# Router logits of x taken from spare score rows through the attention matmul; context layout, xnT placement and last-batch residual reworked

A Trainium2 kernel in raw Bass, reviewed for correctness before it was run.

## The reference

~~~python
import numpy as np
import jax
import jax.numpy as jnp
def _softmax(x, axis=-1):
    return jax.nn.softmax(x, axis=axis)
def _gelu(x):
    return jax.nn.gelu(x, approximate=True)
def _silu(x):
    return jax.nn.silu(x)
def _sigmoid(x):
    return jax.nn.sigmoid(x)
def _layernorm(x, axis=-1, eps=1e-05):
    m = jnp.mean(x, axis=axis, keepdims=True)
    v = jnp.var(x, axis=axis, keepdims=True)
    return (x - m) / jnp.sqrt(v + eps)
def _scatter_add(tgt, idx, src, axis=0):
    return tgt.at[idx].add(src)
def _segment_sum(src, seg, n):
    return jax.ops.segment_sum(src, seg, n)
kernel_name = 'mk_flamingo_gated_d1_seqx_r4_17a505'
def setup_inputs(seed: int=0):
    np.random.seed(seed)
    _w = jnp.asarray
    def _rec_inputs():
        import jax
        import jax.numpy as jnp
        _rk = jax.random.key(seed)
        x = 7.22e-05 + 1 * jax.random.normal(jax.random.fold_in(_rk, 1), (8, 112, 256), jnp.float32)
        _lenS = 112 - jax.random.randint(jax.random.fold_in(_rk, 7), (8,), 0, max(1, 112 // 4) + 1, jnp.int32)
        _lenS2 = 375 - jax.random.randint(jax.random.fold_in(_rk, 8), (8,), 0, max(1, 375 // 4) + 1, jnp.int32)
        _ctx_1024P = jax.random.normal(jax.random.fold_in(_rk, 11), (8, 16, 256), jnp.float32)
        _ctx_1024c = jax.random.dirichlet(jax.random.fold_in(_rk, 511), 0.3 * jnp.ones((16,), jnp.float32), (8, 375))
        _ctx_1024t = jnp.einsum('bsk,bkd->bsd', _ctx_1024c, _ctx_1024P)
        _ctx_1024t = _ctx_1024t * jax.lax.rsqrt(jnp.mean(jnp.square(_ctx_1024t)) + 1e-12) * 0.953939
        ctx_1024 = -4.77421e-07 + 0.031248 * (_ctx_1024t + 0.3 * jax.random.normal(jax.random.fold_in(_rk, 611), (8, 375, 256), jnp.float32))
        _g = jax.random.normal(jax.random.fold_in(_rk, 9001), (2, 1), jnp.float32)
        _g = jnp.sign(_g) * jnp.maximum(jnp.abs(_g), 1.0) + (_g == 0) * 1.0
        g_xattn = _g[0]
        g_ffn = _g[1]
        return (x, ctx_1024, g_xattn, g_ffn)
    x, ctx_1024, g_xattn, g_ffn = _rec_inputs()
    def _L0_xattn_setup():
        import jax, jax.numpy as jnp
        import numpy as np
        E, T, H, F = (8, 256, 256, 1024)
        key = jax.random.key(seed)
        k1, k2, k3 = jax.random.split(key, 3)
        x = jax.random.normal(k1, (E, T, H), dtype=jnp.float32)
        w1 = jax.random.normal(k2, (E, F, H), dtype=jnp.float32) * (1.0 / np.sqrt(H))
        w2 = jax.random.normal(k3, (E, F, H), dtype=jnp.float32) * (1.0 / np.sqrt(F))
        return {'x': x, 'w1': w1, 'w2': w2}
    _L0_xattn_all = _L0_xattn_setup()
    _L0_xattn_in = {k: v for k, v in _L0_xattn_all.items() if k in ()}
    del _L0_xattn_all
    def _L0_ffn_setup():
        import jax, jax.numpy as jnp
        import numpy as np
        B, S, D, H, E = (4, 512, 256, 1024, 8)
        key = jax.random.key(seed)
        ks = jax.random.split(key, 8)
        s_d = 1.0 / np.sqrt(D)
        s_h = 1.0 / np.sqrt(H)
        return {'x': jax.random.normal(ks[0], (B, S, D), dtype=jnp.float32), 'gate_w': jax.random.uniform(ks[1], (E, D), jnp.float32, -s_d, s_d), 'gate_b': jax.random.uniform(ks[2], (E,), jnp.float32, -s_d, s_d), 'w1': jax.random.uniform(ks[3], (E, H, D), jnp.float32, -s_d, s_d), 'b1': jax.random.uniform(ks[4], (E, H), jnp.float32, -s_d, s_d), 'w2': jax.random.uniform(ks[5], (E, D, H), jnp.float32, -s_h, s_h), 'b2': jax.random.uniform(ks[6], (E, D), jnp.float32, -s_h, s_h)}
    _L0_ffn_all = _L0_ffn_setup()
    _L0_ffn_in = {k: v for k, v in _L0_ffn_all.items() if k in ('gate_w', 'gate_b', 'w1', 'b1', 'w2', 'b2')}
    del _L0_ffn_all
    return {'x': x, 'ctx_1024': ctx_1024, 'g_xattn': g_xattn, 'g_ffn': g_ffn, 'L0_ffn_gate_w': _L0_ffn_in['gate_w'], 'L0_ffn_gate_b': _L0_ffn_in['gate_b'], 'L0_ffn_w1': _L0_ffn_in['w1'], 'L0_ffn_b1': _L0_ffn_in['b1'], 'L0_ffn_w2': _L0_ffn_in['w2'], 'L0_ffn_b2': _L0_ffn_in['b2']}
def reference(x, ctx_1024, g_xattn, g_ffn, L0_ffn_gate_w, L0_ffn_gate_b, L0_ffn_w1, L0_ffn_b1, L0_ffn_w2, L0_ffn_b2):
    import jax
    import jax.numpy as jnp
    def _L0_xattn_ref(x, w1, w2):
        import jax, jax.numpy as jnp
        import numpy as np
        E, T, H, F = (8, 256, 256, 1024)
        h = jnp.einsum('eth,efh->etf', x, w1)
        g = jax.nn.gelu(h, approximate=True)
        out = jnp.einsum('etf,efh->eth', g, w2)
        return out
    def _L0_ffn_ref(x, gate_w, gate_b, w1, b1, w2, b2):
        import jax, jax.numpy as jnp
        import numpy as np
        B, S, D, H, E = (4, 512, 256, 1024, 8)
        b, s, d = x.shape
        xf = x.reshape(-1, d)
        logits = xf @ gate_w.T + gate_b
        top1 = jnp.argmax(logits, axis=-1)
        out = jnp.zeros_like(xf)
        n_experts = w1.shape[0]
        for e in range(n_experts):
            h = jax.nn.relu(xf @ w1[e].T + b1[e])
            y = h @ w2[e].T + b2[e]
            out = out + jnp.where((top1 == e)[:, None], y, jnp.zeros((), y.dtype))
        return out.reshape(b, s, d)
    x = x + jnp.tanh(g_xattn[0]) * _L0_xattn_ref(_layernorm(x, axis=-1), ctx_1024, ctx_1024)
    x = x + jnp.tanh(g_ffn[0]) * _L0_ffn_ref(_layernorm(x, axis=-1), L0_ffn_gate_w, L0_ffn_gate_b, L0_ffn_w1, L0_ffn_b1, L0_ffn_w2, L0_ffn_b2)
    return x
_drawn_inputs = setup_inputs
def setup_inputs(seed=0):
    import zlib
    import numpy as np
    out = dict(_drawn_inputs(seed))
    spreads = {}
    factors = {'L0_ffn_b1': 5.832, 'L0_ffn_b2': 4.603}
    for name, (base, spread) in spreads.items():
        noise = np.random.default_rng([zlib.crc32(name.encode()), seed]).standard_normal(out[name].shape)
        drawn = base * np.exp(spread * noise) if base else spread * noise
        out[name] = jnp.asarray(drawn.astype(out[name].dtype))
    for name, factor in factors.items():
        out[name] = (out[name] * factor).astype(out[name].dtype)
    return out
~~~

## The kernel before

This version passed the check below.

Parts that the change does not touch are left out, as marked.

~~~python
from contextlib import ExitStack
import concourse.bass as bass
from concourse import mybir
P = 128
ALU = mybir.AluOpType
ACT = mybir.ActivationFunctionType
AX_X = mybir.AxisListType.X
F32 = mybir.dt.float32
BF16 = mybir.dt.bfloat16
F16 = mybir.dt.float16
I32 = mybir.dt.int32
U32 = mybir.dt.uint32
EPS = 1e-5
B, S, D = 8, 112, 256
CTX = 375
E, H = 8, 1024
TOKENS = B * S
KD, KH = D // P, H // P
CC, CR = 3, CTX // 3
DL = D + E
CW = KD * CTX + CC * DL
ROW = D + 4
MEAN, VAR, RSTD, VEPS, X0 = 0, 1, 2, 3, 4
RAW = X0 + D
SL = S + E
CHUNKS = TOKENS // P
WARM = 10
AHEAD = 4
EARLY = 3
HEAD = 2
C = E + 1
BLOCKS = C
MAX_OVER = CHUNKS - 1
SLOTS = MAX_OVER * C
SMALL = KD * E + E + E * KH + 2
LEAST = -3.4e38
NOWHERE = 65536.0
def gated_cross_attention_moe(nc, x, x_rest, ctx_pair, ctx, small, w1t, w2t, b2, out):
    x2_dram = nc.dram_tensor("x2_rows", (TOKENS, ROW), F32, kind="Internal").ap()
    with ExitStack() as stack:
        def sb(name, shape, dt=F32):
            return stack.enter_context(nc.sbuf_tensor(name, shape, dt))
        def ps(name, shape):
            return stack.enter_context(nc.psum_tensor(name, shape, F32))
        def sem(name):
            return stack.enter_context(nc.semaphore(name))
        w1 = sb("w1", [P, E, KD * H])
        w2 = sb("w2", [P, E, KH * D])
        b2b = sb("b2b", [P, E * D])
        smalls = sb("smalls", [P, SMALL])
        gw, gb = smalls[:, 0:KD * E], smalls[:, KD * E:(KD + 1) * E]
        b1, gates = smalls[:, (KD + 1) * E:SMALL - 2], smalls[:, SMALL - 2:SMALL]
        tg = sb("tg", [P, 2])
        region = sb("region", [P, B * CW])
        cxs = region[:, :].rearrange("p (b n) -> p b n", b=B)
        pair_T, pair = region[:, 0:HEAD * KD * CTX], region[:, HEAD * KD * CTX:HEAD * CW]
        hid = region[:, 0:2 * H].rearrange("p (q n) -> p q n", q=2)
        hidT = region[:, 2 * H:4 * H].rearrange("p (q k n) -> p q k n", q=2, k=KH)
        xg = region[:, 4 * H:4 * H + (BLOCKS + 2) * ROW].rearrange("p (j n) -> p j n", j=BLOCKS + 2)
        xgn = region[:, 7 * H:7 * H + 2 * D].rearrange("p (q n) -> p q n", q=2)
        xgT = region[:, 7 * H + 2 * D:7 * H + 4 * D].rearrange("p (q n) -> p q n", q=2)
        xn2 = w2[:, E - 1, 0:EARLY * D].rearrange("p (b n) -> p b n", b=EARLY)
        gel = w1[:, E - 1, 0:2 * CC * S].rearrange("p (q n) -> p q n", q=2)
        pick_x = w1[:, E - 1, H:H + EARLY * P].rearrange("p (b n) -> p b n", b=EARLY)
        xn = w1[:, E - 2, 0:B * D].rearrange("p (b n) -> p b n", b=B)
        x2 = sb("x2", [P, B, ROW + E])
        xnT = sb("xnT", [P, 2, KD * SL])
        g_mean = sb("g_mean", [P, P])
        still = sb("still", [P, P])
        gw_sum = sb("gw_sum", [P, E])
        pick_r0 = sb("pick_r0", [P, B, P], F16)
        pick_e0 = sb("pick_e0", [P, B, C], F16)
        stats = sb("stats", [P, 6])
        stats2 = sb("stats2", [P, 6])
        mv = sb("mv", [P, B, 5])
        power = sb("power", [P, 1])
# ... lines 77 to 127 left out
        xg0_ps = [banks[2], banks[0]]
        at_ps = banks[3:5]
        gm_ps = banks[7]
        sc_ps = [banks[1], banks[5]]
        tok0_ps, tok_ps = banks[0], banks[1]
        cnt_ps = tok_ps[:, 2 * SLOTS:2 * SLOTS + C]
        h_ps = banks[0:2]
        hT_ps = banks[2:6]
        y_ps, xgT_ps = banks[6], banks[7]
        y_over_ps = banks[7]
        def ranks(b):
            return {3: banks[6], 6: banks[1], B - 1: banks[6]}.get(b, rk_ps)
        def context_T(b):
            if b < HEAD:
                return pair_T[:, b * KD * CTX:(b + 1) * KD * CTX]
            return cxs[:, b, 0:KD * CTX]
        def context_rows(b):
            if b < HEAD:
                return pair[:, b * CC * DL:(b + 1) * CC * DL]
            return cxs[:, b, KD * CTX:CW]
        x_in = [sem("x_in0"), sem("x_in1"), sem("x_in2")]
        small_in, b2_in = sem("small_in"), [sem("b2_in0"), sem("b2_in1")]
        pair_T_in, pair_in = sem("pair_T_in"), sem("pair_in")
        cx_in = [sem(f"cx_in{b}") for b in range(HEAD, B)]
        w1_in = [sem(f"w1_in{e}") for e in range(E)]
        w2_in = [sem(f"w2_in{e}") for e in range(E)]
        pool_step = sem("pool_step")
        ident_ok, gmean_ok, consts_ok = sem("ident_ok"), sem("gmean_ok"), sem("consts_ok")
        still_ok, gw_sum_ok = sem("still_ok"), sem("gw_sum_ok")
        tg_ok, veps_ok = sem("tg_ok"), sem("veps_ok")
        s1_ok, stats_ok, rstd_ok, xn_ok = sem("s1_ok"), sem("stats_ok"), sem("rstd_ok"), sem("xn_ok")
        xnT_done, xnT_ok = sem("xnT_done"), sem("xnT_ok")
        sc_done, gel_ok = sem("sc_done"), sem("gel_ok")
        at_done, x2_ok = sem("at_done"), sem("x2_ok")
        s2_ok, stats2_ok, rstd2_ok, xn2_ok = sem("s2_ok"), sem("stats2_ok"), sem("rstd2_ok"), sem("xn2_ok")
        gm_done, gwc_ok = sem("gm_done"), sem("gwc_ok")
        cg_ok, lg_done, xl_ok = sem("cg_ok"), sem("lg_done"), sem("xl_ok")
        x2_stored = sem("x2_stored")
        dve_step = sem("dve_step")
        lg_ok, mx_ok, cand_ok = sem("lg_ok"), sem("mx_ok"), sem("cand_ok")
        first_ok, oh_ok, is_e0_ok, empty0_ok = sem("first_ok"), sem("oh_ok"), sem("is_e0_ok"), sem("empty0_ok")
        rk_done, rank_read, rank_ok = sem("rk_done"), sem("rank_read"), sem("rank_ok")
        pick_x_ok, picks0_ok, placed = sem("pick_x_ok"), sem("picks0_ok"), sem("placed")
        pick_last_ok, place_last_ok, cnt_done = sem("pick_last_ok"), sem("place_last_ok"), sem("cnt_done")
        cum_ok = sem("cum_ok")
        std_ok, half_done, half_ok = sem("std_ok"), sem("half_done"), sem("half_ok")
# ... lines 174 to 189 left out
        @block.sync
        def _(sp):
            def load_expert(e):
                sp.dma_start(w1[:, e, :], w1t[e]).then_inc(w1_in[e], 16)
                sp.dma_start(w2[:, e, :], w2t[e]).then_inc(w2_in[e], 16)
            def load_x(b):
                return sp.dma_start(x2[0:S, b, X0:RAW], x[b * S:(b + 1) * S])
            for b in range(HEAD):
                load_x(b).then_inc(x_in[b], 16)
            sp.dma_start(pair_T, ctx_pair[:, 0:HEAD * KD * CTX]).then_inc(pair_T_in, 16)
            sp.dma_start(x2[0:S, HEAD:B, :], x_rest).then_inc(x_in[HEAD], 16)
            sp.dma_start(pair, ctx_pair[:, HEAD * KD * CTX:HEAD * CW]).then_inc(pair_in, 16)
            for b in range(HEAD, B):
                sp.dma_start(cxs[:, b, :], ctx[b - HEAD]).then_inc(cx_in[b - HEAD], 16)
            load_expert(0)
            sp.dma_start(b2b[:, 0:D], b2[0:D].partition_broadcast(P)).then_inc(b2_in[0], 16)
            load_expert(1)
            sp.wait_ge(xnT_done, B)
            sp.wait_ge(xgT_done, 1)
            sp.wait_ge(first_in[1], 16)
            sp.wait_ge(xg_in[0], 16)
            load_expert(2)
            sp.dma_start(b2b[:, D:E * D], b2[D:E * D].partition_broadcast(P)).then_inc(b2_in[1], 16)
            for e in range(3, E):
                load_expert(e)
        @block.gpsimd
        def _(pool):
# ... lines 217 to 225 left out
            def inverse_std(v):
                pool.tensor_tensor(v[:, 3:4], v[:, 1:2], eps[0:S, :], ALU.add).then_inc(veps_ok, 1)
                veps[0] += 1
                pool.wait_ge(veps_ok, veps[0])
                return pool.tensor_tensor(v[:, 2:3], v[:, 3:4], power[0:S, :], ALU.pow)
            def of_x(b):
                pool.wait_ge(stats_ok, b + 1)
                inverse_std(mv[0:S, b, :]).then_inc(rstd_ok, 1)
            def std_of_x(b):
                pool.wait_ge(rstd_ok, b + 1)
                pool.tensor_tensor(mv[0:S, b, 4:5], mv[0:S, b, 3:4], mv[0:S, b, 2:3], ALU.mult).then_inc(std_ok, 1)
            def of_x2(b):
                pool.wait_ge(stats2_ok, b + 1)
                inverse_std(x2[0:S, b, MEAN:X0]).then_inc(rstd2_ok, 1)
            def pick(b, group):
                pool.wait_ge(rank_ok, group)
                pool.tensor_scalar(pick_r0[0:S, b, :], iota_r[0:S, :], rank[0:S, b:b + 1], None,
                                   ALU.is_equal).then_inc(picks0_ok, 1)
            def place():
                n = B - 1
                pool.wait_ge(oh_ok, 5)
                pool.tensor_tensor(pick_e0[0:S, 0:n, :], oh[0:S, 0:n, :],
                                   idw[0:S, 0:n].unsqueeze(2).to_broadcast([S, n, C]), ALU.mult).then_inc(placed, 1)
            def running_count(b):
                pool.wait_ge(oh_ok, max(1, b - 2))
                if b >= 2:
                    pool.wait_ge(cum_ok, b - 1)
                pool.tensor_tensor(cum[0:S, b, :], cum[0:S, b - 1, :], oh[0:S, b - 1, :], ALU.add).then_inc(cum_ok, 1)
            for b in range(2):
                of_x(b)
# ... lines 256 to 340 left out
            for j in range(BLOCKS):
                pool.wait_ge(o_ok, j + 1)
                scatter(xg[:, j, X0:ROW], to_row0[:, j:j + 1]).then_inc(out_done[0], 16)
            def over_scatter(m):
                with pool.If(n_over > m):
                    q = (m + 1) % 2
                    pool.wait_ge(o_ok, BLOCKS + 1 + m)
                    scatter(xg[:, BLOCKS + q, X0:ROW], to_over[:, q:q + 1]).then_inc(out_done[1], 16)
                    pool.wait_ge(out_done[1], 16 * (m + 1))
                    if m + 2 < MAX_OVER:
# ... lines 351 to 358 left out
        def _(act):
            act.dma_start(smalls[:], small).then_inc(small_in, 16)
            act.wait_ge(ident_ok, 1)
            act.activation(unused[:, 0:1], ident[:, 0:1], ACT.Tanh)
            act.wait_ge(small_in, 16)
            act.activation(tg[:], gates, ACT.Tanh).then_inc(tg_ok, 1)
            act.activation(unused[:, 1:2], ident[:, 0:1], ACT.Gelu_apprx_tanh)
            def xnT_copy(b):
                act.wait_ge(xnT_done, b + 1)
                if b >= 2:
                    act.wait_ge(lg_done, b - 1)
                act.activation(xnT[:, b % 2, :].rearrange("p (k n) -> p k n", k=KD)[:, :, 0:S],
                               xnT_ps[:, 0:KD * S].rearrange("p (k n) -> p k n", k=KD), ACT.Copy).then_inc(xnT_ok, 1)
            def gelu(b):
                scored = sc_ps[b % 2][0:CR, 0:CC * SL].rearrange("p (c n) -> p c n", c=CC)
                act.wait_ge(sc_done, b + 1)
                if b >= 2:
                    act.wait_ge(at_done, b - 1)
                act.activation(gel[0:CR, b % 2, :].rearrange("p (c n) -> p c n", c=CC), scored[:, :, 0:S],
                               ACT.Gelu_apprx_tanh).then_inc(gel_ok, 1)
            def gate_share(b):
                scored = sc_ps[b % 2][0:CR, 0:CC * SL].rearrange("p (c n) -> p c n", c=CC)
                act.wait_ge(pair_in if b < HEAD else cx_in[b - HEAD], 16)
                act.activation(context_rows(b)[0:CR, :].rearrange("p (c n) -> p c n", c=CC)[:, :, D:DL], scored[:, :, S:SL],
                               ACT.Copy).then_inc(cg_ok, 1)
            def x_share(b):
                act.wait_ge(lg_done, b + 1)
                act.wait_ge(std_ok, b + 1)
                act.activation(x2[0:S, b, RAW:ROW + E], at_ps[b % 2][0:S, DL:DL + E], ACT.Copy,
                               scale=mv[0:S, b, 4:5]).then_inc(xl_ok, 1)
            def store_x2(b):
                act.wait_ge(rstd2_ok, b + 1)
                act.dma_start(x2_dram[b * S:(b + 1) * S, :], x2[0:S, b, 0:ROW]).then_inc(x2_stored, 16)
            def expert_0():
                act.wait_ge(is_e0_ok, 1)
                for b in range(EARLY):
                    act.wait_ge(picks0_ok, b + 1)
                    act.activation(pick_x[0:S, b, :], pick_r0[0:S, b, :], ACT.Copy,
                                   scale=is_e0[0:S, b:b + 1]).then_inc(pick_x_ok, 1)
            def first_halves():
                act.wait_ge(half_done, 1)
                act.activation(xgT[:, 0, 0:P], xg0_ps[0][:, 0:P], ACT.Copy).then_inc(half_ok, 1)
                act.wait_ge(xgT_done, 1)
                act.activation(xgT[:, 0, P:2 * P], xg0_ps[1][:, 0:P], ACT.Copy).then_inc(xgT_ok, 1)
            def xgT_copy(j, q, turned=xgT_ps):
                act.wait_ge(xgT_done, j + 1)
                act.activation(xgT[:, q, :], turned[:, 0:D], ACT.Copy).then_inc(xgT_ok, 1)
            xnT_copy(0)
            xnT_copy(1)
            gelu(0)
            x_share(0)
            gate_share(0)
            for b in range(B):
                if b + 1 < B:
                    gelu(b + 1)
                    x_share(b + 1)
                if b + 2 < B:
                    xnT_copy(b + 2)
                if b + 1 < B:
                    gate_share(b + 1)
                if b == B - 2:
                    expert_0()
                if b >= 1:
                    store_x2(b - 1)
                if b == B - 1:
                    first_halves()
            store_x2(B - 1)
            def relu(j, q, e, later=True, pairs=(0, 2)):
                if later:
                    act.wait_ge(y_done, j - 1)
# ... lines 429 to 443 left out
            def h0_copy(m, q):
                act.wait_ge(h_done, 2 * m + 1)
                act.activation(hid[:, q, 0:H // 2], h_ps[0][:], ACT.Copy).then_inc(h0_ok, 1)
            act.wait_ge(ctrl_ok, 1)
            n_over = act.value_load(ctrl[0:1, 2 * MAX_OVER:2 * MAX_OVER + 1], min_val=0, max_val=MAX_OVER)
# ... lines 449 to 464 left out
        def _(dve):
            def stats_x(b):
                dve.wait_ge(x_in[min(b, HEAD)], 16)
                if b >= 1:
                    dve.wait_ge(stats_ok, b)
                dve.bn_stats(stats[0:S, :], x2[0:S, b, X0:RAW]).then_inc(s1_ok, 1)
                dve.wait_ge(s1_ok, b + 1)
                dve.bn_aggr(mv[0:S, b, 0:2], stats[0:S, :]).then_inc(stats_ok, 1)
            def norm_x(b):
                dve.wait_ge(rstd_ok, b + 1)
                dve.tensor_scalar(xn[0:S, b, :], x2[0:S, b, X0:RAW], mv[0:S, b, 0:1], mv[0:S, b, 2:3],
                                  ALU.subtract, ALU.mult).then_inc(xn_ok, 1)
            def centre_gates(q):
                dve.wait_ge(gm_done, 1)
                dve.tensor_tensor(xnT[:, q, :].rearrange("p (k n) -> p k n", k=KD)[:, :, S:SL],
                                  gw.rearrange("p (k e) -> p k e", k=KD),
                                  gm_ps[:, 0:E].unsqueeze(1).to_broadcast([P, KD, E]), ALU.subtract).then_inc(gwc_ok, 1)
            def add_attention(b):
                dve.wait_ge(at_done, b + 1)
                dve.wait_ge(xl_ok, b + 1)
                dve.scalar_tensor_tensor(out=x2[0:S, b, X0:ROW + E], in0=at_ps[b % 2][0:S, 0:DL], scalar=tg[0:S, 0:1],
                                         in1=x2[0:S, b, X0:ROW + E], op0=ALU.mult, op1=ALU.add).then_inc(x2_ok, 1)
            def stats_x2(b):
                dve.wait_ge(x2_ok, b + 1)
                if b >= 1:
                    dve.wait_ge(stats2_ok, b)
                dve.bn_stats(stats2[0:S, :], x2[0:S, b, X0:RAW]).then_inc(s2_ok, 1)
            def join_x2(b):
                dve.wait_ge(s2_ok, b + 1)
                dve.bn_aggr(x2[0:S, b, MEAN:MEAN + 2], stats2[0:S, :]).then_inc(stats2_ok, 1)
            def residual(b):
                add_attention(b)
                stats_x2(b)
                join_x2(b)
            def norm_x2(b):
                dve.wait_ge(rstd2_ok, b + 1)
                dve.tensor_scalar(xn2[0:S, b, :], x2[0:S, b, X0:RAW], x2[0:S, b, MEAN:MEAN + 1],
                                  x2[0:S, b, RSTD:RSTD + 1], ALU.subtract, ALU.mult).then_inc(xn2_ok, 1)
            def logits(b, n):
                dve.wait_ge(rstd2_ok, b + n)
                for c in range(b, b + n):
                    dve.scalar_tensor_tensor(out=lg[0:S, c, :], in0=x2[0:S, c, RAW:ROW + E], scalar=x2[0:S, c, RSTD:RSTD + 1],
                                             in1=gb[0:S, :], op0=ALU.mult, op1=ALU.add).then_inc(lg_ok, 1)
            def largest(b, n, group):
                dve.wait_ge(lg_ok, b + n)
                dve.tensor_reduce(mx[0:S, b:b + n], lg[0:S, b:b + n], AX_X, ALU.max).then_inc(mx_ok, 1)
            def candidates(b, n, group):
                dve.wait_ge(mx_ok, group)
                for c in range(b, b + n):
                    dve.scalar_tensor_tensor(out=cand[0:S, c, :], in0=lg[0:S, c, :], scalar=mx[0:S, c:c + 1],
                                             in1=iota_e[0:S, :], op0=ALU.is_equal, op1=ALU.mult).then_inc(cand_ok, 1)
            def first_one(b, n, group):
                dve.wait_ge(cand_ok, b + n)
                dve.tensor_reduce(first[0:S, b:b + n], cand[0:S, b:b + n], AX_X, ALU.max).then_inc(first_ok, 1)
            def one_hot(b, n, group):
                dve.wait_ge(first_ok, group)
                classes = iota_c0 if b < EARLY else iota_c
                dve.tensor_tensor(oh[0:S, b:b + n], classes[0:S, :].unsqueeze(1).to_broadcast([S, n, C]),
                                  first[0:S, b:b + n].unsqueeze(2).to_broadcast([S, n, C]),
# ... lines 524 to 534 left out
            def own_count(b, n, group):
                dve.wait_ge(rk_done, group)
                dve.tensor_tensor(rk[0:S, b:b + n], ranks(b)[0:S, b * C:(b + n) * C].rearrange("p (b e) -> p b e", b=n),
                                  oh[0:S, b:b + n], ALU.mult).then_inc(rank_read, 1)
            def rank_of(b, n, group):
                dve.wait_ge(rank_read, group)
                dve.tensor_reduce(rank[0:S, b:b + n], rk[0:S, b:b + n], AX_X, ALU.add).then_inc(rank_ok, 1)
            def rank_one(b, group):
                dve.wait_ge(rk_done, group)
# ... lines 544 to 547 left out
            def place(b):
                dve.wait_ge(oh_ok, 6)
                dve.tensor_scalar(pick_e0[0:S, b, :], oh[0:S, b, :], idw[0:S, b:b + 1], None, ALU.mult).then_inc(place_last_ok, 1)
            def pick(b, group):
                dve.wait_ge(rank_ok, group)
# ... lines 553 to 556 left out
            dve.wait_ge(small_in, 16)
            dve.tensor_tensor(gw_sum[:], gw[:, 0:E], gw[:, E:KD * E], ALU.add).then_inc(gw_sum_ok, 1)
            norm_x(0)
            stats_x(1)
# ... lines 561 to 585 left out
                if b == 4:
                    route(3, 1, 2)
                    own_count(0, 3, 1)
                    rank_of(0, 3, 1)
                if b == 5:
                    route(4, 1, 3)
                if b == 6:
                    own_count(3, 2, 2)
                    rank_of(3, 2, 2)
            route(6, 1, 5)
            rank_one(5, 3)
            route(7, 1, 6)
            place(7)
            rank_one(6, 4)
            rank_one(7, 5)
            pick(7, 5)
            pick(6, 4)
            dve.wait_ge(tok0_done, 1)
            dve.tensor_scalar(from_row0[:], tok0_ps[:, 0:C], -1.0, 0.0, ALU.add, ALU.max).then_inc(rows0_ok, 1)
            dve.tensor_scalar(empty0[:], tok0_ps[:, 0:C], 0.0, NOWHERE, ALU.is_equal, ALU.mult).then_inc(empty0_ok, 1)
            dve.wait_ge(empty0_ok, 1)
            dve.scalar_tensor_tensor(out=to_row0[:], in0=tok0_ps[:, 0:C], scalar=-1.0, in1=empty0[:], op0=ALU.add,
                                     op1=ALU.add).then_inc(to_rows0_ok, 1)
            steps = [0]
            def step(instruction):
# ... lines 611 to 613 left out
            def over_control():
# ... lines 615 to 618 left out
                dve.wait_ge(cnt_read, 1)
                step(dve.tensor_reduce(over[:], flags[:], AX_X, ALU.add))
                step(dve.tensor_tensor(cum2[:], upto[:], over[:].unsqueeze(1).to_broadcast([P, C, C]), ALU.mult))
                step(dve.tensor_reduce(over_upto[:], cum2[:], AX_X, ALU.add))
                step(dve.tensor_tensor(before[:], over_upto[:].unsqueeze(1).to_broadcast([P, MAX_OVER, C]),
                                       iota_j[:].unsqueeze(2).to_broadcast([P, MAX_OVER, C]), ALU.is_le))
# ... lines 625 to 633 left out
            def over_picks():
# ... lines 635 to 649 left out
                dve.tensor_scalar(pick_k[0:S, :, 0:SLOTS], pick_k[0:S, :, 0:SLOTS], row_1[0:S, 0:1], None,
                                  ALU.mult).then_inc(picks_ok, 1)
            def over_table():
                dve.wait_ge(tok_done, 1)
                step(dve.tensor_copy(id1[:], tok_ps[:, 0:SLOTS]))
                dve.scalar_tensor_tensor(out=id1[:], in0=tok_ps[:, SLOTS:2 * SLOTS], scalar=float(S), in1=id1[:],
                                         op0=ALU.mult, op1=ALU.add).then_inc(tok_read, 1)
                dve.wait_ge(tok_read, 1)
                dve.tensor_scalar(from_row[:], id1[:], -1.0, 0.0, ALU.add, ALU.max)
                step(dve.tensor_scalar(empty[:], id1[:], 0.0, NOWHERE, ALU.is_equal, ALU.mult))
                dve.scalar_tensor_tensor(out=to_row[:], in0=id1[:], scalar=-1.0, in1=empty[:], op0=ALU.add,
                                         op1=ALU.add).then_inc(rows_ok, 1)
            def norm_block(j, q, rows, later=True):
                if later:
                    dve.wait_ge(xgT_done, j - 1)
                dve.tensor_scalar(xgn[:, q, :], rows[:, X0:ROW], rows[:, MEAN:MEAN + 1], rows[:, RSTD:RSTD + 1],
                                  ALU.subtract, ALU.mult).then_inc(xgn_ok, 1)
            def relu_pair(j, q, e, k):
                dve.wait_ge(hT_done, 4 * j + k + 1)
# ... lines 669 to 676 left out
            def bias_2(e, rows):
                dve.scalar_tensor_tensor(out=rows[:, X0:ROW], in0=b2b[:, bass.ds(e * D, D)], scalar=tg[:, 1:2],
                                         in1=rows[:, X0:ROW], op0=ALU.mult, op1=ALU.add).then_inc(base_ok, 1)
            def finish(j, rows, y=y_ps):
                dve.wait_ge(base_ok, j + 1)
                dve.wait_ge(y_done, j + 1)
                dve.scalar_tensor_tensor(out=rows[:, X0:ROW], in0=y[:, 0:D], scalar=tg[:, 1:2], in1=rows[:, X0:ROW],
                                         op0=ALU.mult, op1=ALU.add).then_inc(o_ok, 1)
            over_control()
            dve.wait_ge(first_in[1], 16)
# ... lines 687 to 755 left out
        def _(pe):
            def turn_xn(b):
# ... lines 758 to 760 left out
                for k in range(KD):
                    mm = pe.transpose(xnT_ps[:, k * S:(k + 1) * S], xn[0:S, b, k * P:(k + 1) * P], ident[0:S, 0:S])
                mm.then_inc(xnT_done, 1)
            def scores(b):
                pe.wait_ge(xnT_ok, b + 1)
                pe.wait_ge(pair_T_in if b < HEAD else cx_in[b - HEAD], 16)
                if b >= 2:
                    pe.wait_ge(cg_ok, b - 1)
                for c in range(CC):
                    for k in range(KD):
                        mm = pe.matmul(sc_ps[b % 2][0:CR, c * SL:(c + 1) * SL],
                                       context_T(b)[:, k * CTX + c * CR:k * CTX + (c + 1) * CR],
                                       xnT[:, b % 2, k * SL:(k + 1) * SL], start=(k == 0), stop=(k == KD - 1))
                mm.then_inc(sc_done, 1)
            def x_logits(b):
                if b >= 2:
                    pe.wait_ge(x2_ok, b - 1)
                for k in range(KD):
                    mm = pe.matmul(at_ps[b % 2][0:S, DL:DL + E], xnT[:, b % 2, k * SL:k * SL + S],
                                   xnT[:, b % 2, k * SL + S:(k + 1) * SL], start=(k == 0), stop=(k == KD - 1))
                mm.then_inc(lg_done, 1)
            def attend(b):
                pe.wait_ge(gel_ok, b + 1)
                pe.wait_ge(cg_ok, b + 1)
                pe.wait_ge(xl_ok, b + 1)
                for c in range(CC):
                    mm = pe.matmul(at_ps[b % 2][0:S, 0:DL], gel[0:CR, b % 2, c * S:(c + 1) * S],
                                   context_rows(b)[0:CR, c * DL:(c + 1) * DL], start=(c == 0), stop=(c == CC - 1))
                mm.then_inc(at_done, 1)
            flat = oh[0:S].rearrange("p b e -> p (b e)")
            def same_batch(b, n, **flags):
                return pe.matmul(ranks(b)[0:S, b * C:(b + n) * C], tri[0:S, :], flat[:, b * C:(b + n) * C], **flags)
            def running(b, n, **flags):
                pe.wait_ge(cum_ok, b + n - 1)
                return pe.matmul(ranks(b)[0:S, b * C:(b + n) * C], ones[0:S, 0:S],
                                 cum[0:S].rearrange("p b e -> p (b e)")[:, b * C:(b + n) * C], **flags)
            def rank_sums(b, n):
                running(b, n, start=True, stop=False)
                same_batch(b, n, start=False, stop=True).then_inc(rk_done, 1)
            def first_half(k):
                for b in range(EARLY):
                    pe.wait_ge(pick_x_ok, b + 1)
                    mm = pe.matmul(xg0_ps[k][:, 0:P], xn2[0:S, b, k * P:(k + 1) * P], pick_x[0:S, b, :],
                                   start=(b == 0), stop=(b == EARLY - 1))
                return mm
            def tokens(b):
                return pe.matmul(tok0_ps[:, 0:C], pick_r0[0:S, b, :], pick_e0[0:S, b, :],
                                 start=(b == 0), stop=(b == 6))
            def turn_block(j, q):
                pe.wait_ge(xgn_ok, j)
                for k in range(KD):
                    mm = pe.transpose(xgT_ps[:, k * P:(k + 1) * P], xgn[:, q, k * P:(k + 1) * P], ident[:])
                mm.then_inc(xgT_done, 1)
            def up(j, parts=range(KH)):
                e = max(j - 1, 0)
# ... lines 816 to 820 left out
                for part in parts:
# ... lines 822 to 824 left out
                    for n in range(KD):
                        if j == 0 and n == 1:
                            pe.wait_ge(xgT_ok, 1)
                        mm = pe.matmul(hT_ps[k][:, part % 2 * P:(part % 2 + 1) * P],
                                       w1[:, e, n * H + part * P:n * H + (part + 1) * P],
                                       xgT[:, j % 2, n * P:(n + 1) * P], start=(n == 0), stop=(n == KD - 1))
                    if part % 2 == 1:
                        mm.then_inc(hT_done, 1)
            def down(j, q, e, parts=range(KH), y=y_ps):
                for part in parts:
                    pe.wait_ge((hTa_ok, hTd_ok)[part // 2 % 2], 4 * j + part // 4 * 2 + part % 2 + 1)
                    mm = pe.matmul(y[:, 0:D], hidT[:, q, part, :], w2[:, e, part * D:(part + 1) * D],
                                   start=(part == 0), stop=(part == KH - 1))
                if part == KH - 1:
                    mm.then_inc(y_done, 1)
            def keep_warm(n):
                for _ in range(n):
                    pe.matmul(sc_ps[1][:, 0:P], still[:], still[:], start=True, stop=True)
            pe.wait_ge(still_ok, 1)
            keep_warm(WARM)
            pe.wait_ge(ident_ok, 1)
            turn_xn(0)
            pe.wait_ge(gmean_ok, 1)
            pe.wait_ge(gw_sum_ok, 1)
            pe.matmul(gm_ps[:, 0:E], g_mean[:], gw_sum[:], start=True, stop=True).then_inc(gm_done, 1)
            keep_warm(1)
            pe.wait_ge(gwc_ok, 1)
            scores(0)
            turn_xn(1)
            x_logits(0)
            pe.wait_ge(gwc_ok, 2)
            for b in range(B):
                if b + 1 < B:
                    scores(b + 1)
                    x_logits(b + 1)
                if b == 5:
                    pe.wait_ge(consts_ok, 12)
                    rank_sums(0, 3)
                if b + 2 < B:
                    turn_xn(b + 2)
                attend(b)
                if b == 6:
                    pe.wait_ge(oh_ok, 3)
                    rank_sums(3, 2)
# ... lines 869 to 887 left out
            for b in (7, 6):
                pe.wait_ge(pick_last_ok, 8 - b)
                mm = tokens(b)
            mm.then_inc(tok0_done, 1)
            pe.matmul(cnt_ps, ones[0:S, :], cum[0:S, B - 1, :], start=True, stop=False)
            pe.matmul(cnt_ps, ones[0:S, :], oh[0:S, B - 1, :], start=False, stop=True).then_inc(cnt_done, 1)
# ... lines 894 to 903 left out
            for b in range(B):
                mm = pe.matmul(tok_ps[:, 0:2 * SLOTS], pick_r[0:S, b, :], pick_k[0:S, b, :],
                               start=(b == 0), stop=(b == B - 1))
            mm.then_inc(tok_done, 1)
            up(2, range(KH // 2, KH))
            for j in range(1, E - 1):
# ... lines 910 to 915 left out
            def up_over(m, q, e, later=True):
                pe.wait_ge(xgT_ok, BLOCKS + m + 1)
                for n, read in enumerate((h0_ok, h1_ok)):
                    if later:
                        pe.wait_ge(read, m)
                    for k in range(KD):
                        mm = pe.matmul(h_ps[n][:], xgT[:, q, k * P:(k + 1) * P],
                                       w1[:, e, k * H + n * 512:k * H + (n + 1) * 512],
                                       start=(k == 0), stop=(k == KD - 1))
                    mm.then_inc(h_done, 1)
            def turn_hidden(m, q):
                pe.wait_ge(h0_ok, m + 1)
# ... lines 928 to 930 left out
                for k in range(KH // 2):
                    for r in range(2):
                        mm = pe.transpose(hT_ps[k][:, r * P:(r + 1) * P],
                                          hid[:, q, (2 * k + r) * P:(2 * k + r + 1) * P], ident[:])
                    mm.then_inc(hT_done, 1)
            pe.wait_ge(ctrl_ok, 1)
            n_over = pe.value_load(ctrl[0:1, 2 * MAX_OVER:2 * MAX_OVER + 1], min_val=0, max_val=MAX_OVER)
# ... lines 938 to 970 left out
                            pe.wait_ge(o_ok, BLOCKS + m)
                            with pe.If(n_over > m + 1):
                                next_over(m, q)
                            end_over(m, q)
def kernel(x, ctx_1024, g_xattn, g_ffn, L0_ffn_gate_w, L0_ffn_gate_b, L0_ffn_w1, L0_ffn_b1, L0_ffn_w2, L0_ffn_b2):
    import numpy as np
    import concourse.bacc as bacc
    from concourse.bass_utils import run_bass_kernel_spmd
    ctx = np.asarray(ctx_1024)
    ctx_T = ctx.transpose(0, 2, 1).reshape(B, KD, P, CTX).transpose(0, 2, 1, 3).reshape(B, P, KD * CTX)
    ctx_rows = np.pad(ctx.reshape(B, CC, CR, D).transpose(0, 2, 1, 3),
                      ((0, 0), (0, P - CR), (0, 0), (0, DL - D))).reshape(B, P, CC * DL)
    arrays = {
        "x": np.ascontiguousarray(np.asarray(x)[0:HEAD]).reshape(HEAD * S, D),
        "x_rest": np.ascontiguousarray(np.pad(np.asarray(x)[HEAD:B].transpose(1, 0, 2),
                                                 ((0, 0), (0, 0), (X0, E)))),
        "ctx_pair": np.ascontiguousarray(np.concatenate([*ctx_T[0:HEAD], *ctx_rows[0:HEAD]], axis=1)),
        "ctx": np.ascontiguousarray(np.concatenate([ctx_T[HEAD:B], ctx_rows[HEAD:B]], axis=2)),
        "small": np.ascontiguousarray(np.concatenate([
            np.asarray(L0_ffn_gate_w).reshape(E, KD, P).transpose(2, 1, 0).reshape(P, KD * E),
            np.tile(np.asarray(L0_ffn_gate_b), (P, 1)),
            np.asarray(L0_ffn_b1).reshape(E, KH, P).transpose(2, 0, 1).reshape(P, E * KH),
            np.tile(np.asarray(g_xattn), (P, 1)), np.tile(np.asarray(g_ffn), (P, 1))], axis=1)),
        "w1t": np.ascontiguousarray(
            np.asarray(L0_ffn_w1).reshape(E, H, KD, P).transpose(0, 3, 2, 1)).reshape(E, P, KD * H),
        "w2t": np.ascontiguousarray(
            np.asarray(L0_ffn_w2).reshape(E, D, KH, P).transpose(0, 3, 2, 1)).reshape(E, P, KH * D),
        "b2": np.ascontiguousarray(L0_ffn_b2).reshape(E * D),
    }
    nc = bacc.Bacc("TRN2", target_bir_lowering=False, num_devices=1)
    args = [nc.dram_tensor(f"in_{n}", a.shape, mybir.dt.from_np(a.dtype), kind="ExternalInput").ap()
            for n, a in arrays.items()]
    out = nc.dram_tensor("out_rows", (TOKENS, D), F32, kind="ExternalOutput").ap()
    gated_cross_attention_moe(nc, *args, out)
    result = run_bass_kernel_spmd(nc, [{f"in_{n}": a for n, a in arrays.items()}], core_ids=[0])
    return result.results[0]["out_rows"].reshape(B, S, D)
~~~

## The change

The scores matmul used 125 of 128 stationary columns. The change fills the three spare columns per chunk with gate-weight rows, so scores also yields each token's router logits, and the attention matmul carries them out through one-hot columns of the context rows. This removes the separate `x_logits` matmuls from the tensor queue and uses full 128-row operands. `xnT` moves into the not-yet-loaded last expert's `w2`, and the last batch's residual no longer waits for the scaled logits, which `add_last_logits` adds afterwards.

~~~diff
--- before.py
+++ after.py
@@ -16,10 +16,12 @@
 E, H = 8, 1024
 TOKENS = B * S
 KD, KH = D // P, H // P
 CC, CR = 3, CTX // 3
-DL = D + E
-CW = KD * CTX + CC * DL
+SPARE = P - CR
+CT = KD * CC * P
+DL = D + 2 * E
+CW = CT + CC * DL
 ROW = D + 4
 MEAN, VAR, RSTD, VEPS, X0 = 0, 1, 2, 3, 4
 RAW = X0 + D
 SL = S + E
@@ -52,9 +54,9 @@
         b1, gates = smalls[:, (KD + 1) * E:SMALL - 2], smalls[:, SMALL - 2:SMALL]
         tg = sb("tg", [P, 2])
         region = sb("region", [P, B * CW])
         cxs = region[:, :].rearrange("p (b n) -> p b n", b=B)
-        pair_T, pair = region[:, 0:HEAD * KD * CTX], region[:, HEAD * KD * CTX:HEAD * CW]
+        pair_T, pair = region[:, 0:HEAD * CT], region[:, HEAD * CT:HEAD * CW]
         hid = region[:, 0:2 * H].rearrange("p (q n) -> p q n", q=2)
         hidT = region[:, 2 * H:4 * H].rearrange("p (q k n) -> p q k n", q=2, k=KH)
         xg = region[:, 4 * H:4 * H + (BLOCKS + 2) * ROW].rearrange("p (j n) -> p j n", j=BLOCKS + 2)
         xgn = region[:, 7 * H:7 * H + 2 * D].rearrange("p (q n) -> p q n", q=2)
@@ -63,9 +65,9 @@
         gel = w1[:, E - 1, 0:2 * CC * S].rearrange("p (q n) -> p q n", q=2)
         pick_x = w1[:, E - 1, H:H + EARLY * P].rearrange("p (b n) -> p b n", b=EARLY)
         xn = w1[:, E - 2, 0:B * D].rearrange("p (b n) -> p b n", b=B)
         x2 = sb("x2", [P, B, ROW + E])
-        xnT = sb("xnT", [P, 2, KD * SL])
+        xnT = w2[:, E - 1, H:H + 2 * KD * SL].rearrange("p (q n) -> p q n", q=2)
         g_mean = sb("g_mean", [P, P])
         still = sb("still", [P, P])
         gw_sum = sb("gw_sum", [P, E])
         pick_r0 = sb("pick_r0", [P, B, P], F16)
@@ -138,14 +140,14 @@
         def ranks(b):
             return {3: banks[6], 6: banks[1], B - 1: banks[6]}.get(b, rk_ps)
         def context_T(b):
             if b < HEAD:
-                return pair_T[:, b * KD * CTX:(b + 1) * KD * CTX]
-            return cxs[:, b, 0:KD * CTX]
+                return pair_T[:, b * CT:(b + 1) * CT]
+            return cxs[:, b, 0:CT]
         def context_rows(b):
             if b < HEAD:
                 return pair[:, b * CC * DL:(b + 1) * CC * DL]
-            return cxs[:, b, KD * CTX:CW]
+            return cxs[:, b, CT:CW]
         x_in = [sem("x_in0"), sem("x_in1"), sem("x_in2")]
         small_in, b2_in = sem("small_in"), [sem("b2_in0"), sem("b2_in1")]
         pair_T_in, pair_in = sem("pair_T_in"), sem("pair_in")
         cx_in = [sem(f"cx_in{b}") for b in range(HEAD, B)]
@@ -160,9 +162,9 @@
         sc_done, gel_ok = sem("sc_done"), sem("gel_ok")
         at_done, x2_ok = sem("at_done"), sem("x2_ok")
         s2_ok, stats2_ok, rstd2_ok, xn2_ok = sem("s2_ok"), sem("stats2_ok"), sem("rstd2_ok"), sem("xn2_ok")
         gm_done, gwc_ok = sem("gm_done"), sem("gwc_ok")
-        cg_ok, lg_done, xl_ok = sem("cg_ok"), sem("lg_done"), sem("xl_ok")
+        cg_ok, xl_ok, spare_ok, last_l_ok = sem("cg_ok"), sem("xl_ok"), sem("spare_ok"), sem("last_l_ok")
         x2_stored = sem("x2_stored")
         dve_step = sem("dve_step")
         lg_ok, mx_ok, cand_ok = sem("lg_ok"), sem("mx_ok"), sem("cand_ok")
         first_ok, oh_ok, is_e0_ok, empty0_ok = sem("first_ok"), sem("oh_ok"), sem("is_e0_ok"), sem("empty0_ok")
@@ -195,11 +197,11 @@
             def load_x(b):
                 return sp.dma_start(x2[0:S, b, X0:RAW], x[b * S:(b + 1) * S])
             for b in range(HEAD):
                 load_x(b).then_inc(x_in[b], 16)
-            sp.dma_start(pair_T, ctx_pair[:, 0:HEAD * KD * CTX]).then_inc(pair_T_in, 16)
+            sp.dma_start(pair_T, ctx_pair[:, 0:HEAD * CT]).then_inc(pair_T_in, 16)
             sp.dma_start(x2[0:S, HEAD:B, :], x_rest).then_inc(x_in[HEAD], 16)
-            sp.dma_start(pair, ctx_pair[:, HEAD * KD * CTX:HEAD * CW]).then_inc(pair_in, 16)
+            sp.dma_start(pair, ctx_pair[:, HEAD * CT:HEAD * CW]).then_inc(pair_in, 16)
             for b in range(HEAD, B):
                 sp.dma_start(cxs[:, b, :], ctx[b - HEAD]).then_inc(cx_in[b - HEAD], 16)
             load_expert(0)
             sp.dma_start(b2b[:, 0:D], b2[0:D].partition_broadcast(P)).then_inc(b2_in[0], 16)
@@ -365,27 +367,32 @@
             act.activation(unused[:, 1:2], ident[:, 0:1], ACT.Gelu_apprx_tanh)
             def xnT_copy(b):
                 act.wait_ge(xnT_done, b + 1)
                 if b >= 2:
-                    act.wait_ge(lg_done, b - 1)
+                    act.wait_ge(sc_done, b - 1)
                 act.activation(xnT[:, b % 2, :].rearrange("p (k n) -> p k n", k=KD)[:, :, 0:S],
                                xnT_ps[:, 0:KD * S].rearrange("p (k n) -> p k n", k=KD), ACT.Copy).then_inc(xnT_ok, 1)
-            def gelu(b):
-                scored = sc_ps[b % 2][0:CR, 0:CC * SL].rearrange("p (c n) -> p c n", c=CC)
+            def spare_rows(b):
+                scored = sc_ps[b % 2][P - 32:P, 0:CC * SL].rearrange("p (c n) -> p c n", c=CC)
                 act.wait_ge(sc_done, b + 1)
                 if b >= 2:
                     act.wait_ge(at_done, b - 1)
+                act.activation(gel[P - 32:P, b % 2, :].rearrange("p (c n) -> p c n", c=CC), scored[:, :, 0:S],
+                               ACT.Copy).then_inc(spare_ok, 1)
+            def gelu(b):
+                scored = sc_ps[b % 2][0:CR, 0:CC * SL].rearrange("p (c n) -> p c n", c=CC)
+                act.wait_ge(spare_ok, b + 1)
                 act.activation(gel[0:CR, b % 2, :].rearrange("p (c n) -> p c n", c=CC), scored[:, :, 0:S],
                                ACT.Gelu_apprx_tanh).then_inc(gel_ok, 1)
             def gate_share(b):
                 scored = sc_ps[b % 2][0:CR, 0:CC * SL].rearrange("p (c n) -> p c n", c=CC)
                 act.wait_ge(pair_in if b < HEAD else cx_in[b - HEAD], 16)
-                act.activation(context_rows(b)[0:CR, :].rearrange("p (c n) -> p c n", c=CC)[:, :, D:DL], scored[:, :, S:SL],
+                act.activation(context_rows(b)[0:CR, :].rearrange("p (c n) -> p c n", c=CC)[:, :, D:D + E], scored[:, :, S:SL],
                                ACT.Copy).then_inc(cg_ok, 1)
             def x_share(b):
-                act.wait_ge(lg_done, b + 1)
+                act.wait_ge(at_done, b + 1)
                 act.wait_ge(std_ok, b + 1)
-                act.activation(x2[0:S, b, RAW:ROW + E], at_ps[b % 2][0:S, DL:DL + E], ACT.Copy,
+                act.activation(x2[0:S, b, RAW:ROW + E], at_ps[b % 2][0:S, D + E:DL], ACT.Copy,
                                scale=mv[0:S, b, 4:5]).then_inc(xl_ok, 1)
             def store_x2(b):
                 act.wait_ge(rstd2_ok, b + 1)
                 act.dma_start(x2_dram[b * S:(b + 1) * S, :], x2[0:S, b, 0:ROW]).then_inc(x2_stored, 16)
@@ -404,19 +411,20 @@
                 act.wait_ge(xgT_done, j + 1)
                 act.activation(xgT[:, q, :], turned[:, 0:D], ACT.Copy).then_inc(xgT_ok, 1)
             xnT_copy(0)
             xnT_copy(1)
+            spare_rows(0)
             gelu(0)
-            x_share(0)
             gate_share(0)
             for b in range(B):
                 if b + 1 < B:
-                    gelu(b + 1)
-                    x_share(b + 1)
+                    spare_rows(b + 1)
                 if b + 2 < B:
                     xnT_copy(b + 2)
                 if b + 1 < B:
+                    gelu(b + 1)
                     gate_share(b + 1)
+                x_share(b)
                 if b == B - 2:
                     expert_0()
                 if b >= 1:
                     store_x2(b - 1)
@@ -479,12 +487,19 @@
                 dve.tensor_tensor(xnT[:, q, :].rearrange("p (k n) -> p k n", k=KD)[:, :, S:SL],
                                   gw.rearrange("p (k e) -> p k e", k=KD),
                                   gm_ps[:, 0:E].unsqueeze(1).to_broadcast([P, KD, E]), ALU.subtract).then_inc(gwc_ok, 1)
             def add_attention(b):
+                n = D + E if b < B - 1 else D
                 dve.wait_ge(at_done, b + 1)
-                dve.wait_ge(xl_ok, b + 1)
-                dve.scalar_tensor_tensor(out=x2[0:S, b, X0:ROW + E], in0=at_ps[b % 2][0:S, 0:DL], scalar=tg[0:S, 0:1],
-                                         in1=x2[0:S, b, X0:ROW + E], op0=ALU.mult, op1=ALU.add).then_inc(x2_ok, 1)
+                if b < B - 1:
+                    dve.wait_ge(xl_ok, b + 1)
+                dve.scalar_tensor_tensor(out=x2[0:S, b, X0:X0 + n], in0=at_ps[b % 2][0:S, 0:n], scalar=tg[0:S, 0:1],
+                                         in1=x2[0:S, b, X0:X0 + n], op0=ALU.mult, op1=ALU.add).then_inc(x2_ok, 1)
+            def add_last_logits():
+                b = B - 1
+                dve.wait_ge(xl_ok, B)
+                dve.scalar_tensor_tensor(out=x2[0:S, b, RAW:ROW + E], in0=at_ps[b % 2][0:S, D:D + E], scalar=tg[0:S, 0:1],
+                                         in1=x2[0:S, b, RAW:ROW + E], op0=ALU.mult, op1=ALU.add).then_inc(last_l_ok, 1)
             def stats_x2(b):
                 dve.wait_ge(x2_ok, b + 1)
                 if b >= 1:
                     dve.wait_ge(stats2_ok, b)
@@ -501,8 +516,10 @@
                 dve.tensor_scalar(xn2[0:S, b, :], x2[0:S, b, X0:RAW], x2[0:S, b, MEAN:MEAN + 1],
                                   x2[0:S, b, RSTD:RSTD + 1], ALU.subtract, ALU.mult).then_inc(xn2_ok, 1)
             def logits(b, n):
                 dve.wait_ge(rstd2_ok, b + n)
+                if b + n == B:
+                    dve.wait_ge(last_l_ok, 1)
                 for c in range(b, b + n):
                     dve.scalar_tensor_tensor(out=lg[0:S, c, :], in0=x2[0:S, c, RAW:ROW + E], scalar=x2[0:S, c, RSTD:RSTD + 1],
                                              in1=gb[0:S, :], op0=ALU.mult, op1=ALU.add).then_inc(lg_ok, 1)
             def largest(b, n, group):
@@ -591,8 +608,9 @@
                     route(4, 1, 3)
                 if b == 6:
                     own_count(3, 2, 2)
                     rank_of(3, 2, 2)
+            add_last_logits()
             route(6, 1, 5)
             rank_one(5, 3)
             route(7, 1, 6)
             place(7)
@@ -767,26 +785,20 @@
                 if b >= 2:
                     pe.wait_ge(cg_ok, b - 1)
                 for c in range(CC):
                     for k in range(KD):
-                        mm = pe.matmul(sc_ps[b % 2][0:CR, c * SL:(c + 1) * SL],
-                                       context_T(b)[:, k * CTX + c * CR:k * CTX + (c + 1) * CR],
+                        mm = pe.matmul(sc_ps[b % 2][:, c * SL:(c + 1) * SL],
+                                       context_T(b)[:, (k * CC + c) * P:(k * CC + c + 1) * P],
                                        xnT[:, b % 2, k * SL:(k + 1) * SL], start=(k == 0), stop=(k == KD - 1))
                 mm.then_inc(sc_done, 1)
-            def x_logits(b):
-                if b >= 2:
-                    pe.wait_ge(x2_ok, b - 1)
-                for k in range(KD):
-                    mm = pe.matmul(at_ps[b % 2][0:S, DL:DL + E], xnT[:, b % 2, k * SL:k * SL + S],
-                                   xnT[:, b % 2, k * SL + S:(k + 1) * SL], start=(k == 0), stop=(k == KD - 1))
-                mm.then_inc(lg_done, 1)
             def attend(b):
                 pe.wait_ge(gel_ok, b + 1)
                 pe.wait_ge(cg_ok, b + 1)
-                pe.wait_ge(xl_ok, b + 1)
+                if b >= 2:
+                    pe.wait_ge(x2_ok, b - 1)
                 for c in range(CC):
-                    mm = pe.matmul(at_ps[b % 2][0:S, 0:DL], gel[0:CR, b % 2, c * S:(c + 1) * S],
-                                   context_rows(b)[0:CR, c * DL:(c + 1) * DL], start=(c == 0), stop=(c == CC - 1))
+                    mm = pe.matmul(at_ps[b % 2][0:S, 0:DL], gel[:, b % 2, c * S:(c + 1) * S],
+                                   context_rows(b)[:, c * DL:(c + 1) * DL], start=(c == 0), stop=(c == CC - 1))
                 mm.then_inc(at_done, 1)
             flat = oh[0:S].rearrange("p b e -> p (b e)")
             def same_batch(b, n, **flags):
                 return pe.matmul(ranks(b)[0:S, b * C:(b + n) * C], tri[0:S, :], flat[:, b * C:(b + n) * C], **flags)
@@ -850,14 +862,13 @@
             keep_warm(1)
             pe.wait_ge(gwc_ok, 1)
             scores(0)
             turn_xn(1)
-            x_logits(0)
+            keep_warm(2)
             pe.wait_ge(gwc_ok, 2)
             for b in range(B):
                 if b + 1 < B:
                     scores(b + 1)
-                    x_logits(b + 1)
                 if b == 5:
                     pe.wait_ge(consts_ok, 12)
                     rank_sums(0, 3)
                 if b + 2 < B:
@@ -976,11 +987,17 @@
     import numpy as np
     import concourse.bacc as bacc
     from concourse.bass_utils import run_bass_kernel_spmd
     ctx = np.asarray(ctx_1024)
-    ctx_T = ctx.transpose(0, 2, 1).reshape(B, KD, P, CTX).transpose(0, 2, 1, 3).reshape(B, P, KD * CTX)
-    ctx_rows = np.pad(ctx.reshape(B, CC, CR, D).transpose(0, 2, 1, 3),
-                      ((0, 0), (0, P - CR), (0, 0), (0, DL - D))).reshape(B, P, CC * DL)
+    gate_w = np.pad(np.asarray(L0_ffn_gate_w).reshape(E, KD, P).transpose(1, 2, 0), ((0, 0), (0, 0), (0, CC * SPARE - E)))
+    ctx_T = np.concatenate([ctx.transpose(0, 2, 1).reshape(B, KD, P, CC, CR),
+                            np.broadcast_to(gate_w.reshape(KD, P, CC, SPARE), (B, KD, P, CC, SPARE))], axis=4)
+    ctx_T = ctx_T.transpose(0, 2, 1, 3, 4).reshape(B, P, CT)
+    ctx_rows = np.zeros((B, P, CC, DL), ctx.dtype)
+    ctx_rows[:, 0:CR, :, 0:D] = ctx.reshape(B, CC, CR, D).transpose(0, 2, 1, 3)
+    for e in range(E):
+        ctx_rows[:, CR + e % SPARE, e // SPARE, D + E + e] = 1
+    ctx_rows = ctx_rows.reshape(B, P, CC * DL)
     arrays = {
         "x": np.ascontiguousarray(np.asarray(x)[0:HEAD]).reshape(HEAD * S, D),
         "x_rest": np.ascontiguousarray(np.pad(np.asarray(x)[HEAD:B].transpose(1, 0, 2),
                                                  ((0, 0), (0, 0), (X0, E)))),
~~~

## The check

The check is the build for the chip, then a run in the instruction-level simulator with its race detector on. The run must end, and the outputs must be finite and agree with the reference within bounds. The ways it can end:

A. it passes
B. a data race: two accesses to the same memory (SBUF, PSUM or DRAM) that nothing orders, a PSUM bank conflict among them
C. a semaphore race: a wait that different increments can meet, or an increment or clear that is not ordered with a wait and can change what the wait sees
D. deadlock or hang: instructions wait on each other for ever, whether the build finds the cycle, the simulator stops, or the run times out
E. NaN or inf turns up in an output or on the way
F. wrong values: finite, but they differ from the reference by more than the check allows
G. a read of memory that was never written or still holds another tile's data, or an access out of bounds
H. the build refuses the kernel: no space, an operand or instruction that the hardware rules do not allow, or a check of the builder such as low-precision accumulation
I. the chip stops the program with an error

## The review, before the run

**PSUM banks, highest risk.**
- For b < 7, `x_share(b)` (ACT) reads `at_ps[b % 2]` after `at_done`. DVE reads the same bank only after `dve.wait_ge(xl_ok, b + 1)`, so the two are ordered.
- For b = 7 that wait is skipped. ACT reads `at_ps[1][0:S, D + E:DL]` and DVE reads `at_ps[1][0:S, 0:n]`, both released by `at_done` 8.
- The bytes are disjoint and both accesses are reads, so no value can change under a byte-level model. The Trainium skill's PSUM page, however, counts ACT-read against DVE-read on one bank and quadrant as a collision. No line closes this; it matters only if the detector counts read pairs.
- `add_last_logits` reads bank 4 after `x2_ok` 8. `hT_ps[2]` is the same bank, written by `up(0)`. The function precedes `route(6,1,5)` on DVE, so a tensor-engine guard on `oh_ok` 5 would cover it, but a guard on `x2_ok` 8 would not. The guarding lines are not shown.
- `attend(b)` waits `x2_ok >= b-1`, so `add_attention(b-2)` is done. That instruction waited for `x_share(b-2)`, so both readers of the bank are finished.
- `sc_ps`: `scores(b)` waits `cg_ok >= b-1` and follows `attend(b-2)`. That covers `gelu(b-2)` by `gel_ok`, and `spare_rows(b-2)` through `act.wait_ge(spare_ok, b + 1)`.
- `keep_warm(2)` writes bank 5 before `scores(1)`, when nothing reads it.

**SBUF reuse.**
- `xnT` occupies `w2[:, 7, 1024:1504]`; `xn2` occupies 0:768 of the same row. They do not overlap.
- The load of expert 7 follows `sp.wait_ge(xgT_done, 1)`, which the tensor engine signals after all scores. Those scores waited on `xnT_ok` and `gwc_ok`, so the writers are covered too.
- `xnT_copy(b)` waits `sc_done >= b-1`. Its only remaining reader, `scores(b-2)`, is therefore done.
- `gel`: `spare_rows(b)` waits `at_done >= b-1`. Rows 96–127 are copied, then `gelu` overwrites 0–124 after `spare_ok`. Rows 125–127 keep raw logits, so all 128 rows are written before `attend`.
- `x2`: the store covers 0:260, while the last logits use 260:268. `logits(7,1)` waits `last_l_ok`.
- Space: `region` grows by 8·42·4 = 1344 bytes per partition, and the dropped `xnT` frees 1920.

**Progress.**
- ACT trip b needs `scores(b+1)` and `turn_xn(b+2)`, both before `attend(b)` on the tensor queue. From ACT they wait only for copies from earlier ACT trips.
- `x_share(b)` then waits for `attend(b)`, whose `gelu(b)` and `gate_share(b)` ran one trip earlier.
- `gelu(7)` and `gate_share(7)` precede `expert_0()`, so `attend(7)` is not held behind it.
- `spare_ok`, `gel_ok`, `cg_ok` and `xl_ok` each reach 8. `last_l_ok` reaches 1.
- No visible use of `lg_done` remains.

**Layout.**
- CT = 2·3·128 = 768, DL = 272, CW = 768 + 816 = 1584.
- Host order (k, c, 128) matches `(k * CC + c) * P`.
- Expert e sits at chunk e//3, row 125 + e%3. The one-hot uses the same indices, column D+E+e. The ninth slot is zero.
- Rows 125–127 are zero in columns 0:D+E, and `gate_share` writes only rows 0:125, so raw logits cannot leak into attention.
- Columns: 3·120 = 360 and 272, both at most 512. ACT starts at partition 96 with 32 rows, which is legal.

**Numerics.** The logits of x use uncentred gate rows. Since `xn` has zero mean over D, xn·gw equals xn·(gw − mean) up to fp32 rounding. The scale `mv[..., 4]` restores x − mean. The one-hot product adds only zeros.

**Least trust:** the unordered ACT and DVE reads of bank 4 for the last batch, then that bank's reuse by `up(0)`. A detector that treats reads as compatible lets the first through, and the position of `add_last_logits` makes the second likely safe.

A 0.53, B 0.36, C 0.01, D 0.03, E 0.01, F 0.03, G 0.01, H 0.01, I 0.01

Forecast: A.

## The result

The version failed with a data race.

~~~text
PsumBankConflict: PSUM bank conflict (core 0): DVE READ(bank4) and the earlier Activation READ(bank4) both use PSUM bank 4, partitions 0-31, and nothing orders them: the earlier instruction is Activation instruction #53 and engine DVE is only synchronized with Activation instructions through #48. Two engines may not access one 2048-byte PSUM bank within the same 32-partition quadrant at the same time, reads included and whether or not their bytes overlap (here partitions 0-111 on Activation and 0-111 on DVE): the bank is one single-ported RAM per partition and the hardware does not arbitrate. On trn2 the NEFF runs to completion and NRT reports TRAINIUM_NC_ERROR_TYPE_PSUM_COLLISION (NRT_EXEC_COMPLETED_WITH_ERR, code 1004), a colliding read can return corrupted data and a colliding Activation or DVE write is mostly dropped; measured for every pairing of a PE write, an Activation read or write and a DVE read or write in one block, clean across quadrants and across banks. Order the two with a semaphore wait, or put them on different banks. (neuron-cc's scheduler fences such pairs, in a pass concourse does not run; Tile serializes the accesses to each PSUM bank.)
Prior Instruction I-647 : ACT Activation wait:S[std_ok]>=8 out=[dt.float32@x2_set+2136:[[2144, 112], [1, 8]]] in=[dt.float32@bank4_set+264:[[512, 112], [1, 8]], 0, dt.float32@mv_set+39:[[40, 112], [1, 1]], 0] func=ActivationFunctionType.Copy  update:S[xl_ok]++1
Current Instruction I-1228 : DVE TensorScalarPtr wait:S[at_done]>=8 out=[dt.float32@x2_set+1880:[[2144, 112], [1, 256]]] in=[dt.float32@bank4_set:[[512, 112], [1, 256]], dt.float32@tg_set:[[2, 112], [1, 1]], dt.float32@x2_set+1880:[[2144, 112], [1, 256]]] op0=AluOpType.mult reverse0=False op1=AluOpType.add reverse1=False apply_transpose=False is_tensor_scalar_addr=False is_scalar_tensor_tensor=True is_tensor_tensor_scan=False negate_second_output=False  update:S[x2_ok]++1
~~~

## The repair

A later version passed the same check. Against the failing version:

~~~diff
--- before.py
+++ after.py
@@ -417,19 +417,19 @@
             gate_share(0)
             for b in range(B):
                 if b + 1 < B:
                     spare_rows(b + 1)
                 if b + 2 < B:
                     xnT_copy(b + 2)
                 if b + 1 < B:
                     gelu(b + 1)
                     gate_share(b + 1)
-                x_share(b)
+                    x_share(b)
                 if b == B - 2:
                     expert_0()
                 if b >= 1:
                     store_x2(b - 1)
                 if b == B - 1:
                     first_halves()
             store_x2(B - 1)
             def relu(j, q, e, later=True, pairs=(0, 2)):
                 if later:
@@ -490,18 +490,21 @@
             def add_attention(b):
                 n = D + E if b < B - 1 else D
                 dve.wait_ge(at_done, b + 1)
                 if b < B - 1:
                     dve.wait_ge(xl_ok, b + 1)
                 dve.scalar_tensor_tensor(out=x2[0:S, b, X0:X0 + n], in0=at_ps[b % 2][0:S, 0:n], scalar=tg[0:S, 0:1],
                                          in1=x2[0:S, b, X0:X0 + n], op0=ALU.mult, op1=ALU.add).then_inc(x2_ok, 1)
             def add_last_logits():
                 b = B - 1
+                dve.wait_ge(std_ok, B)
+                dve.tensor_scalar(x2[0:S, b, RAW:ROW + E], at_ps[b % 2][0:S, D + E:DL], mv[0:S, b, 4:5], None,
+                                  ALU.mult).then_inc(xl_ok, 1)
                 dve.wait_ge(xl_ok, B)
                 dve.scalar_tensor_tensor(out=x2[0:S, b, RAW:ROW + E], in0=at_ps[b % 2][0:S, D:D + E], scalar=tg[0:S, 0:1],
                                          in1=x2[0:S, b, RAW:ROW + E], op0=ALU.mult, op1=ALU.add).then_inc(last_l_ok, 1)
             def stats_x2(b):
                 dve.wait_ge(x2_ok, b + 1)
                 if b >= 1:
                     dve.wait_ge(stats2_ok, b)
                 dve.bn_stats(stats2[0:S, :], x2[0:S, b, X0:RAW]).then_inc(s2_ok, 1)
             def join_x2(b):
~~~

## Which parts matter

Each of these was run through the same check:

- only the part of the repair at lines 426 to 426 (from `x_share(b)`) of the failing version: deadlocked ("DeadlockException: Deadlock detected! / simulate(): machine quiescent with 23 timeline(s) still parked — deadlock: /   core 0 I-1232: parked on SemWait { wait: SyncWait { sync_type: semaphore, id: 155, ant_name: Some("xl_ok"), wait_mode: sem_ge_imm, wait_value: Some(8), wait_reg: None }, receive_overhead_ns: 7 }")
- only the part of the repair at lines 499 to 499 (from `dve.wait_ge(xl_ok, B)`) of the failing version: failed with a data race, as before

## Why

**The fault.** `at_ps = banks[3:5]`, so for the last batch `at_ps[7 % 2]` is bank 4, the bank in the message. Two engines read it and nothing orders them:

- ACT, in `x_share(b)`: `act.wait_ge(at_done, b + 1)`, then a read of `at_ps[b % 2][0:S, D + E:DL]`. This is the prior instruction: offset 264, 8 columns, `update:S[xl_ok]++1`.
- DVE, in `add_attention(b)`: for b = 7, n = D = 256. The wait on `xl_ok` stands under `if b < B - 1:`, so only `dve.wait_ge(at_done, b + 1)` remains. This is the current instruction: 256 columns from offset 0, `wait:S[at_done]>=8`.

`attend(7)` raises `at_done` to 8 and releases both. ACT also needs `std_ok` at 8, which does not order it against DVE.

In the earlier version both `attend(b)` and `add_attention(b)` waited for `xl_ok` at b + 1, and either wait put the ACT access first. The change moved the ACT read behind `at_done`, took the wait out of `attend(b)`, and kept it in `add_attention(b)` for b = 0 to 6 but not for b = 7.

**The message's numbers.** These count the ACT instructions printed, from 1, DMA starts included and waits not.

- The opening DMA, three activations, two `xnT_copy`, `spare_rows(0)`, `gelu(0)` and `gate_share(0)` are #1 to #9.
- Trip 0 adds 5, and trips 1 to 5 add 6 each, which reaches #44.
- Trip 6 has `spare_rows(7)`, `gelu(7)`, `gate_share(7)` and `x_share(6)` at #45 to #48. Three `expert_0` copies and one store follow, at #49 to #52.
- `x_share(7)` is #53.

DVE's last knowledge of ACT is `xl_ok` at 7, from `add_attention(6)`, which is #48. The `at_done` 8 route carries it only to `gate_share(7)`, #47. Both figures agree with the message.

The columns are disjoint (0–255 and 264–271), but both reads cover partitions 0–111 of one bank. The rule goes by bank and quadrant, not by bytes.

**The repair.** It needs two parts together.

- Indenting `x_share(b)` under `if b + 1 < B:` removes the ACT read of bank 4 for b = 7. Alone it leaves `xl_ok` at seven increments. `add_last_logits`, after the DVE loop, waits for eight, and nothing left in the code gives the eighth. That run deadlocked with `wait_value: Some(8)` on `xl_ok`.
- The new `dve.tensor_scalar(...)` in `add_last_logits` does the scaling on DVE and gives the eighth increment. Alone it leaves the ACT read in place, and that run raced as before.

Together they cure the fault: `add_attention(7)`, the scaling and the last addition all read bank 4 from DVE's one queue, so no second engine reads the bank there.

The eighth `xl_ok` increment cannot come early, because `add_attention(6)` has already waited for seven. The kept `dve.wait_ge(xl_ok, B)` now orders DVE's write of `x2[..., RAW:ROW + E]` before DVE's read of it. The new `dve.wait_ge(std_ok, B)` takes over ACT's wait for the GpSimd write of `mv[..., 4]`. It guards the moved operand and does not touch the bank conflict. Its necessity was not run.

The repair leaves the new context layout, the spare rows, the one-hot columns and the moved `xnT` as they were, and the repaired version passes, so none of them had to change to cure the fault.

**Not settled.** Waiting for `xl_ok` in every `add_attention` would also order the pair, at the cost of putting ACT's copy before the last residual (not run). The failing run stopped at this conflict, so it does not show whether the ACT read had a further conflict later.

## On a chip

Yes, when the two reads overlap in time, which is possible since `at_done` 8 releases both. The Trainium skill's PSUM page measured ScalarE-read against VectorE-read on one bank and quadrant, disjoint columns included: the run completes with error 1004 and colliding readers mostly get wrong data; here that would be the last batch's residual or router logits. No chip run of this kernel is shown.

## The review in hindsight

The review found the exact pair and named it as the least trusted place, yet forecast A. The sentence "The bytes are disjoint and both accesses are reads, so no value can change under a byte-level model" holds for that model alone, and the next sentence of the review cites the rule that denies it for PSUM. The step that went wrong is "it matters only if the detector counts read pairs": the cited page makes such a pair a fault on the chip, and the check lists a PSUM bank conflict among its data races.

The forecast leaned on the case "A detector that treats reads as compatible lets the first through", and nothing supported that the check has such a detector. The page it cites counts reads against reads as collisions and reports wrong data for colliding readers, so the ground for harm was already on the table. The review also wrote "No line closes this", which together with that rule should have decided for B.

Before any run, the code shows it: for b = 7 the only wait left in `add_attention` is `at_done`, which `x_share(7)` waits for too, and nothing makes either read wait for the other.

The second doubt, reuse of bank 4 by `up(0)`, was not what failed, and the repaired version passes with that reuse in place. The counts, the layout and the progress argument agree with the runs: neither the failing run nor the repaired one objected to them.

## What to carry to other kernels

When a change drops a wait because two engines now touch different columns, ask whether those columns share a PSUM bank and a 32-partition quadrant. If they do, something must still order the two accesses, reads against reads included. Check special-cased last trips separately: a guard such as `if b < B - 1` can remove the only edge between two engines. When work moves to another engine, check that its semaphore increment moves with it and cannot come out of order with the others; if it is lost, a later wait for the full count may never complete.
